# A change to a kernel

A Trainium2 kernel in Tile for eight cores. Each change is traced through the code before it is run; then its result is given, and at the end why.

## The inputs

From the reference program:

~~~python
kernel_name = 'mk_adj_resnorm_d2_adj_r2_de5e19'
_drawn_inputs = setup_float32
def setup_float32(seed: int=0):
    np.random.seed(seed)
    _w = jnp.asarray
    def _rec_inputs():
        import jax
        import jax.numpy as jnp
        _gk = jax.random.key(0)
        x = -9.806e-05 + 1 * jax.random.normal(jax.random.fold_in(_gk, 1), (2048, 64), jnp.float32)
        _a = jax.random.bernoulli(jax.random.fold_in(_gk, 2), 0.000976562, (2048, 2048))
        _af = _a.astype(jnp.float32)
        adj = _af
        return (x, adj)
    x, adj = _rec_inputs()
    def _L0_gnn_setup():
        import jax, jax.numpy as jnp
        import numpy as np
        N, D_IN, D_OUT = (4096, 64, 64)
        MAX_NEIGH = 100
        DECAY = 0.5
        key = jax.random.key(0)
        k1, k2, k3, k4 = jax.random.split(key, 4)
        stdv = 1.0 / np.sqrt(D_OUT)
        inputs = {'input': jax.random.normal(k1, (N, D_IN), dtype=jnp.float32), 'adj': jax.random.randint(k2, (N, N), 0, 2).astype(jnp.float32), 'weight': jax.random.uniform(k3, (D_IN, D_OUT), minval=-stdv, maxval=stdv, dtype=jnp.float32), 'bias': jax.random.uniform(k4, (D_OUT,), minval=-stdv, maxval=stdv, dtype=jnp.float32)}
        return inputs
    _L0_gnn_all = _L0_gnn_setup()
    _L0_gnn_in = {k: v for k, v in _L0_gnn_all.items() if k in ('weight', 'bias')}
    del _L0_gnn_all
    def _L1_gnn_setup():
        import jax, jax.numpy as jnp
        import numpy as np
        N, D_IN, D_OUT = (8192, 64, 64)
        AVG_DEG = 32.0
        L2_EPS = 1e-12
        key = jax.random.key(0)
        kx, ka, kw, kb = jax.random.split(key, 4)
        X = jax.random.normal(kx, (N, D_IN), dtype=jnp.float32)
        adj = (jax.random.uniform(ka, (N, N)) < AVG_DEG / N).astype(jnp.float32)
        bound = 1.0 / np.sqrt(2 * D_IN)
        W = jax.random.uniform(kw, (2 * D_IN, D_OUT), dtype=jnp.float32, minval=-bound, maxval=bound)
        b = jax.random.uniform(kb, (D_OUT,), dtype=jnp.float32, minval=-bound, maxval=bound)
        return {'X': X, 'adj': adj, 'W': W, 'b': b}
    _L1_gnn_all = _L1_gnn_setup()
    _L1_gnn_in = {k: v for k, v in _L1_gnn_all.items() if k in ('W', 'b')}
    del _L1_gnn_all
    return {'x': x, 'adj': adj, 'L0_gnn_weight': _L0_gnn_in['weight'], 'L0_gnn_bias': _L0_gnn_in['bias'], 'L1_gnn_W': _L1_gnn_in['W'], 'L1_gnn_b': _L1_gnn_in['b']}
def setup_float32(seed=0):
    import zlib
    import numpy as np
    out = dict(_drawn_inputs(seed))
    spreads = {}
    factors = {'L1_gnn_b': 3.942}
    for name, (base, spread) in spreads.items():
        noise = np.random.default_rng([zlib.crc32(name.encode()), seed]).standard_normal(out[name].shape)
        drawn = base * np.exp(spread * noise) if base else spread * noise
        out[name] = jnp.asarray(drawn.astype(out[name].dtype))
    for name, factor in factors.items():
        out[name] = (out[name] * factor).astype(out[name].dtype)
    return out
def setup_inputs():
    return {k: jnp.asarray(v).astype(jnp.bfloat16) for k, v in setup_float32(0).items()}
~~~

## The kernel

This version passes the check below.

~~~python
from concourse import bass, mybir
BF = mybir.dt.bfloat16
F32 = mybir.dt.float32
I16 = mybir.dt.int16
ALU = mybir.AluOpType
ACT = mybir.ActivationFunctionType
ENG = mybir.EngineType
def input_shard_spec():
    return {"adj": (("core_a", "core_b", "hbm"), None)}
def kernel(tc, ins, outs):
    nc = tc.nc
    with tc.sbuf_pool(name="sb", bufs=1) as sb, tc.psum_pool(name="ps", bufs=1) as ps:
        with tc.manual_schedule(engines={ENG.PE, ENG.Activation, ENG.DVE, ENG.SP, ENG.Pool}):
            body(tc, nc, ins, outs, sb, ps)
def body(tc, nc, ins, outs, sb, ps):
    x, adj, w0, b0 = ins["x"], ins["adj"], ins["L0_gnn_weight"], ins["L0_gnn_bias"]
    w1, b1 = ins["L1_gnn_W"], ins["L1_gnn_b"]
    out = outs[0]
    V, S, G, T = nc.vector, nc.scalar, nc.gpsimd, nc.tensor
    one = lambda p, n: nc.const_aps.tensor(1.0, [p, n], BF)
    at = sb.tile([128, 16, 256], BF, name="at")
    for lo, hi in ((12, 16), (6, 12), (0, 6)):
        nc.sync.dma_start_transpose(out=at[:, lo:hi, :], in_=adj[:, 128 * lo:128 * hi])
    wz = sb.tile([128, 256], BF, name="wz")
    V.memset(wz[:], 0.0)
    xs = sb.tile([128, 16, 64], BF, name="xs")
    xo = sb.tile([128, 2, 64], BF, name="xo")
    nc.sync.dma_start(out=xs[:], in_=x[:, :].rearrange("(b p) d -> p b d", p=128))
    pid = nc.sync.partition_id()
    nc.sync.dma_start(out=xo[:], in_=x[bass.ds(pid * 256, 256), :].rearrange("(t p) d -> p t d", p=128))
    G.dma_start(out=wz[0:64, 0:128].rearrange("k (s o) -> k s o", s=2),
                        in_=w1[:, :].rearrange("(s k) o -> k s o", s=2))
    G.dma_start(out=wz[0:64, 128:192], in_=w0[:, :])
    ident = sb.tile([128, 128], BF, name="ident")
    V.memset(ident[:], 0.0)
    tri = sb.tile([128, 128], BF, name="tri")
    V.memset(tri[:], -128.0)
    rx = sb.tile([128, 2, 192], BF, name="rx")
    V.memset(rx[:], 0.0)
    for t in range(2):
        V.memset(rx[64 * t:64 * t + 64, t, 0:64], -1.0 / 64)
    eps1 = sb.tile([128, 1], F32, name="eps1")
    V.memset(eps1[:], 1e-5)
    def diag(ap, n, fill, op, base=0):
        G.affine_select(out=ap, in_=ap, compare_op=op, fill=fill, base=base, pattern=[[-1, n]], channel_multiplier=1)
    diag(ident[:], 128, 1.0, ALU.not_equal)
    diag(tri[:], 128, 0.0, ALU.is_ge)
    diag(tri[:], 128, 12800.0, ALU.not_equal)
    for t in range(2):
        diag(rx[64 * t:64 * t + 64, t, 0:64], 64, 63.0 / 64, ALU.not_equal)
    b0c = sb.tile([128, 1], BF, name="b0c")
    for h in range(2):
        G.dma_start(out=b0c[64 * h:64 * h + 64, :], in_=b0[:].unsqueeze(1))
    b0f = sb.tile([128, 1], F32, name="b0f")
    b1r = sb.tile([1, 64], BF, name="b1r")
    G.dma_start(out=b1r[:], in_=b1[:].unsqueeze(0))
    G.tensor_copy(b0f[:], b0c[:])
    wm = sb.tile([128, 1], F32, name="wm")
    S.activation(out=wm[:], in_=eps1[:], func=ACT.Sqrt)
    pw0 = ps.tile([128, 512], F32, name="pw0", tag="pv", bufs=5)
    def warm(n):
        for _ in range(n):
            T.matmul(pw0[:], lhsT=one(128, 128), rhs=one(128, 512), start=True, stop=True)
    warm(7)
    su = ps.tile([128, 512], F32, name="su", tag="su")
    m = sb.tile([128, 16, 256], BF, name="m")
    w = sb.tile([128, 16, 256], I16, name="w")
    def mask(lo, hi):
        V.tensor_scalar(out=m[:, lo:hi, :], in0=at[:, lo:hi, :], scalar1=0.0, scalar2=None, op0=ALU.not_equal)
    pS = ps.tile([128, 2, 16], F32, name="pS", tag="pG1")
    after = sb.tile([128, 2, 16], BF, name="after")
    def count(lo, hi):
        for b in range(hi - 1, max(lo, 1) - 1, -1):
            for t in range(2):
                T.matmul(pS[:, t, 0:b], lhsT=m[:, b, 128 * t:128 * t + 128], rhs=one(128, b),
                         start=(b == 15 and t == 0), stop=(b == 1), skip_group_check=True)
        hi = min(hi, 15)
        V.tensor_scalar(out=after[:, :, lo:hi], in0=pS[:, :, lo:hi], scalar1=-128.0, scalar2=None, op0=ALU.mult)
    def spread(ap, b):
        for t in range(2):
            T.matmul(ap[:, 128 * t:128 * t + 128], lhsT=after[:, t, b:b + 1].to_broadcast([128, 128]), rhs=ident[:],
                     start=False, stop=True, skip_group_check=True)
    def own(b0_):
        pv = ps.tile([128, 2, 256], F32, name="pv", tag="pv", bufs=5)
        for k in range(2):
            T.matmul(pv[:, k, :], lhsT=tri[:], rhs=m[:, b0_ + k, :], start=(k == 0), stop=(b0_ + k == 15),
                     skip_group_check=True)
        return pv, b0_
    def carry(pvb):
        pv, b0_ = pvb
        for k in (1, 0):
            if b0_ + k < 15:
                spread(pv[:, k, :], b0_ + k)
        return pvb
    def evac(pvb, eng, k0=0, k1=2):
        pv, b0_ = pvb
        if eng is S:
            S.activation(out=w[:, b0_ + k0:b0_ + k1, :], in_=pv[:, k0:k1, :], func=ACT.Relu)
        else:
            V.tensor_scalar(out=w[:, b0_ + k0:b0_ + k1, :], in0=pv[:, k0:k1, :], scalar1=0.0, scalar2=None,
                            op0=ALU.max)
    def agg(t, bs):
        for b in bs:
            for h in range(2):
                T.matmul(pG[t][h * 64:(h + 1) * 64, :], lhsT=xs[:, b + h, :],
                         rhs=w[:, b + h, 128 * t:128 * t + 128].bitcast(BF),
                         start=(b == 14), stop=(b == 0), tile_position=(0, 64 * h))
    mask(14, 16)
    mask(12, 14)
    count(14, 16)
    c14 = own(14)
    cc2 = sb.tile([128, 2, 64], BF, name="cc2")
    S.copy(out=cc2[:], in_=rx[:, 0, 0:64].unsqueeze(1).to_broadcast([128, 2, 64]))
    T.matmul(su[:, 256:384], lhsT=cc2[:].rearrange("k a b -> k (a b)"), rhs=wz[:, 0:128], start=True, stop=True)
    T.matmul(su[:, 384:448], lhsT=wz[:, 128:256], rhs=ident[:, 0:64], start=True, stop=True)
    w0t = sb.tile([128, 2, 64], BF, name="w0t")
    S.copy(out=w0t[:], in_=su[:, 384:448].unsqueeze(1).to_broadcast([128, 2, 64]))
    for t in range(2):
        S.copy(out=rx[64 * t:64 * t + 64, t, 64:192], in_=su[64 * t:64 * t + 64, 256:384])
    count(12, 14)
    c12 = own(12)
    carry(c14)
    T.matmul(su[:, 0:192], lhsT=w0t[:].rearrange("k a b -> k (a b)"), rhs=rx[:, 0, :], start=True, stop=True)
    rg = sb.tile([128, 192], BF, name="rg")
    evac(c14, S)
    evac(carry(c12), S)
    S.copy(out=rg[:], in_=su[:, 0:192])
    mask(8, 12)
    mask(6, 8)
    count(6, 12)
    c10 = own(10)
    c8 = own(8)
    evac(carry(c10), S)
    evac(carry(c8), S)
    c6 = own(6)
    mask(2, 6)
    mask(0, 2)
    carry(c6)
    count(0, 6)
    evac(c6, V)
    c4 = own(4)
    c2 = own(2)
    evac(carry(c4), S)
    evac(carry(c2), V)
    px = su[:, 192:256].bitcast(BF)
    T.transpose(px, xo[:].rearrange("p t d -> p (t d)"), ident[:])
    xt = sb.tile([128, 128], BF, name="xt")
    V.tensor_scalar(out=xt[:], in0=px, scalar1=b0f[:], scalar2=None, op0=ALU.add)
    for b in (1, 0):
        lb = ps.tile([128, 256], F32, name=f"l{b}", tag="pv", bufs=5)
        T.matmul(lb[:], lhsT=tri[:], rhs=m[:, b, :], start=True, stop=False, skip_group_check=True)
        spread(lb[:], b)
        S.activation(out=w[:, b, :], in_=lb[:], func=ACT.Relu)
    pG = [ps.tile([128, 128], F32, name=f"pG{t}", tag=f"pG{t}") for t in range(2)]
    for t in range(2):
        agg(t, range(14, -1, -2))
    U = [ps.tile([128, 192], F32, name=f"U{t}", tag="pv", bufs=5) for t in range(2)]
    gt = [sb.tile([128, 128], BF, name=f"gt{t}") for t in range(2)]
    for t in range(2):
        S.activation(out=gt[t][:], in_=pG[t][:], func=ACT.Copy, scale=float(2 ** 27))
        T.matmul(U[t][:], lhsT=xt[:], rhs=rx[:, t, :], start=True, stop=False)
    for t in range(2):
        T.matmul(U[t][:], lhsT=gt[t][:], rhs=rg[:], start=False, stop=True)
    Z = [ps.tile([128, 64], F32, name=f"Z{t}", tag="pv", bufs=5) for t in range(2)]
    pB = ps.tile([128, 64], F32, name="pB", tag="pv", bufs=5)
    T.matmul(pB[:], lhsT=one(1, 128), rhs=b1r[:], start=True, stop=True)
    pD = ps.tile([128, 2], F32, name="pD", tag="su")
    def degrees(bs):
        for t in range(2):
            for b in bs:
                T.matmul(pD[:, t:t + 1], lhsT=at[:, b, t * 128:(t + 1) * 128], rhs=one(128, 1),
                         start=(t == 0 and b == 0), stop=(b == 15), skip_group_check=True)
    degrees(range(16))
    junk = sb.tile([128, 2, 64], F32, name="junk")
    pair = lambda nm: sb.tile([128, 2], F32, name=nm)
    deg, fl, rd = pair("deg"), pair("fl"), pair("rd")
    mine = [sb.tile([128, 64], BF, name=f"mine{t}") for t in range(2)]
    ss0 = [sb.tile([128, 1], F32, name=f"ss{t}") for t in range(2)]
    r = [sb.tile([128, 1], F32, name=f"r{t}") for t in range(2)]
    for t in range(2):
        S.activation(out=junk[:, t, :], in_=U[t][:, 0:64], func=ACT.Square, accum_out=ss0[t][:])
        S.activation(out=r[t][:], in_=ss0[t][:], func=ACT.Sqrt, scale=1.0 / 64, bias=eps1[:])
        V.reciprocal(r[t][:], r[t][:])
        if t == 0:
            V.tensor_scalar(out=mine[0][:], in0=U[0][:, 128:192], scalar1=r[0][:], scalar2=None, op0=ALU.mult)
    b1b = sb.tile([128, 64], F32, name="b1b")
    V.tensor_copy(b1b[:], pB[:])
    S.activation(out=mine[1][:], in_=U[1][:, 128:192], func=ACT.Copy, scale=r[1][:])
    every = [sb.tile([128, 8, 64], BF, name=f"every{t}") for t in range(2)]
    with tc.collective(replica_groups=[list(range(8))], shared_outs=[every[0][:], every[1][:]], sems=2) as cc:
        for t in range(2):
            cc.remote_dma_broadcast_einops(every[t][:], mine[t][:], remote_sem=cc.sems[t], repeat="R p f -> S p R f")
        for t in range(2):
            cc.wait_inc(cc.sems[t], 16, acquire=[every[t][:]])
    wide = lambda nm, dt: [sb.tile([128, 64], dt, name=f"{nm}{t}") for t in range(2)]
    x1, sx, sxx, al, nsx = wide("x1", F32), pair("sx"), pair("sxx"), pair("al"), pair("nsx")
    for t in range(2):
        S.activation(out=x1[t][:], in_=U[t][:, 0:64], func=ACT.Copy, scale=r[t][:], accum_out=sx[:, t:t + 1])
        S.activation(out=junk[:, t, :], in_=x1[t][:], func=ACT.Square, accum_out=sxx[:, t:t + 1])
    Q, Qb = wide("Q", F32), wide("Qb", BF)
    V.tensor_scalar(out=deg[:], in0=pD[:], scalar1=1.0, scalar2=1.0, op0=ALU.add, op1=ALU.max)
    V.tensor_tensor(out=rd[:, 0:1], in0=deg[:, 0:1], in1=r[0][:], op=ALU.mult)
    V.tensor_tensor(out=rd[:, 1:2], in0=deg[:, 1:2], in1=r[1][:], op=ALU.mult)
    for t in range(2):
        V.scalar_tensor_tensor(out=Q[t][:], in0=b1b[:], scalar=deg[:, t:t + 1], in1=mine[t][:], op0=ALU.mult,
                               op1=ALU.add)
    for t in range(2):
        V.scalar_tensor_tensor(out=Qb[t][:], in0=U[t][:, 64:128], scalar=rd[:, t:t + 1], in1=Q[t][:], op0=ALU.mult,
                               op1=ALU.add)
    for e in range(2):
        for t in range(2):
            for b in range(e, 16, 2):
                T.matmul(Z[t][:], lhsT=at[:, b, t * 128:(t + 1) * 128], rhs=every[e][:, b // 2, :], start=(b == 0),
                         stop=(b == 15))
        if e == 0:
            for t in range(2):
                T.matmul(Z[t][:], lhsT=ident[:], rhs=Qb[t][:], start=False, stop=False)
    sxm = pair("sxm")
    V.tensor_scalar(out=sxm[:], in0=sx[:], scalar1=1.0 / 64, scalar2=None, op0=ALU.mult)
    V.tensor_scalar(out=nsx[:], in0=sx[:], scalar1=-1.0 / 2048, scalar2=None, op0=ALU.mult)
    V.tensor_tensor(out=al[:], in0=sx[:], in1=sxm[:], op=ALU.mult)
    V.tensor_scalar(out=sxx[:], in0=sxx[:], scalar1=64e-5, scalar2=None, op0=ALU.add)
    V.tensor_tensor(out=al[:], in0=sxx[:], in1=al[:], op=ALU.subtract)
    V.scalar_tensor_tensor(out=fl[:], in0=deg[:], scalar=1e-24 / 64, in1=deg[:], op0=ALU.mult, op1=ALU.mult)
    o, u, fin, j1, j2 = wide("o", F32), wide("u", F32), wide("fin", BF), wide("j1", F32), wide("j2", F32)
    so, s2, p2, sm, n, som, A, B, mean, g = [pair(k) for k in (
        "so", "s2", "p2", "sm", "n", "som", "A", "B", "mean", "g")]
    rs = [sb.tile([128, 1], F32, name=f"rs{t}") for t in range(2)]
    full = [sb.tile([32, 8, 256], BF, name=f"full{t}") for t in range(2)]
    def square_sum(t):
        V.scalar_tensor_tensor(out=j1[t][:], in0=o[t][:], scalar=1.0 / 64, in1=o[t][:], op0=ALU.mult, op1=ALU.mult,
                               accum_out=s2[:, t:t + 1])
    def cross_sum(t):
        V.scalar_tensor_tensor(out=j2[t][:], in0=o[t][:], scalar=1.0 / 32, in1=x1[t][:], op0=ALU.mult, op1=ALU.mult,
                               accum_out=p2[:, t:t + 1])
    for t in range(2):
        S.activation(out=o[t][:], in_=Z[t][:], func=ACT.Relu, accum_out=so[:, t:t + 1])
    S.activation(out=g[:], in_=so[:], func=ACT.Square, scale=1.0 / 64)
    square_sum(0)
    cross_sum(0)
    square_sum(1)
    V.tensor_tensor(out=B[:], in0=so[:], in1=nsx[:], op=ALU.mult)
    V.tensor_tensor(out=sm[:], in0=s2[:], in1=fl[:], op=ALU.max)
    S.activation(out=n[:], in_=sm[:], func=ACT.Sqrt, scale=64.0)
    cross_sum(1)
    V.tensor_tensor(out=g[:], in0=s2[:], in1=g[:], op=ALU.subtract)
    V.tensor_tensor(out=A[:], in0=sm[:], in1=al[:], op=ALU.mult)
    V.tensor_tensor(out=B[:], in0=B[:], in1=p2[:], op=ALU.add)
    V.tensor_tensor(out=A[:], in0=A[:], in1=g[:], op=ALU.add)
    for t in range(2):
        S.activation(out=rs[t][:], in_=n[:, t:t + 1], func=ACT.Sqrt, scale=B[:, t:t + 1], bias=A[:, t:t + 1])
    V.tensor_scalar(out=som[:], in0=so[:], scalar1=1.0 / 64, scalar2=None, op0=ALU.mult)
    V.tensor_tensor(out=mean[:], in0=n[:], in1=sxm[:], op=ALU.mult)
    V.scalar_tensor_tensor(out=u[0][:], in0=x1[0][:], scalar=n[:, 0:1], in1=o[0][:], op0=ALU.mult, op1=ALU.add)
    V.tensor_tensor(out=mean[:], in0=mean[:], in1=som[:], op=ALU.add)
    V.scalar_tensor_tensor(out=u[1][:], in0=x1[1][:], scalar=n[:, 1:2], in1=o[1][:], op0=ALU.mult, op1=ALU.add)
    V.reciprocal(rs[0][:], rs[0][:])
    def finish(t):
        V.tensor_scalar(out=fin[t][:], in0=u[t][:], scalar1=mean[:, t:t + 1], scalar2=rs[t][:], op0=ALU.subtract,
                        op1=ALU.mult)
    finish(0)
    V.reciprocal(rs[1][:], rs[1][:])
    finish(1)
    out_v = out[:, :].rearrange("(r t q k) d -> t q r (k d)", r=8, t=2, q=32)
    with tc.collective(replica_groups=[list(range(8))], shared_outs=[full[0][:], full[1][:]], sems=2) as cc:
        for t in range(2):
            cc.remote_dma_broadcast_einops(full[t][:], fin[t][:], remote_sem=cc.sems[t],
                                           repeat="R (q k) d -> S q R (k d)", sizes={"k": 4})
        for t in range(2):
            cc.wait_inc(cc.sems[t], 16, acquire=[full[t][:]])
    for t in range(2):
        nc.sync.dma_start(out=out_v[t], in_=full[t][:])
~~~

## The check

Each version is built for the chip and then run in the instruction-level simulator with its race detector on. The run must end, and the outputs must be finite and agree with the reference within bounds. A version can fail by a data race, a semaphore race, a deadlock, NaN or inf, wrong values, a read of memory that it has not written, or a refusal by the build. The simulator fills memory that was never written with NaN and refuses most reads of bytes that still belong to an earlier tile. Tile gives a tile its slot at its first write; tiles of one tag take their slots in the order in which the code first writes them, while other ready work may be reordered; a deadlock over slots is found when the kernel is built. The race detector takes semaphore waits and drains, with what follows from them, as order. Queue order serves between TensorE's matmuls and transposes, except in the row-tile case below; on another engine it does not order a compute instruction's write after an earlier compute instruction's read, whatever the distance. It also counts as data races, when nothing orders them, two engines on one PSUM bank and 32-partition quadrant, reads included; two matmuls from different row tiles of one tiling mode into one bank and quadrant; and two Pool instructions in which different Q7 cores both read or both write the same 16 partitions, the cores being counted from each operand's start partition. A wait on an engine's compute instruction covers its earlier compute instructions. Most reads of SBUF or PSUM bytes last written under another tensor's name are refused, padding included.

## Change 1, to the kernel above

~~~diff
--- before.py
+++ after.py
@@ -52,8 +52,8 @@
     for h in range(2):
         G.dma_start(out=b0c[64 * h:64 * h + 64, :], in_=b0[:].unsqueeze(1))
     b0f = sb.tile([128, 1], F32, name="b0f")
-    b1r = sb.tile([1, 64], BF, name="b1r")
-    G.dma_start(out=b1r[:], in_=b1[:].unsqueeze(0))
+    b1b = sb.tile([128, 64], BF, name="b1b")
+    G.dma_start(out=b1b[:], in_=b1[:].unsqueeze(0).to_broadcast([128, 64]))
     G.tensor_copy(b0f[:], b0c[:])
     wm = sb.tile([128, 1], F32, name="wm")
     S.activation(out=wm[:], in_=eps1[:], func=ACT.Sqrt)
@@ -159,11 +159,8 @@
     for t in range(2):
         S.activation(out=gt[t][:], in_=pG[t][:], func=ACT.Copy, scale=float(2 ** 27))
         T.matmul(U[t][:], lhsT=xt[:], rhs=rx[:, t, :], start=True, stop=False)
-    for t in range(2):
         T.matmul(U[t][:], lhsT=gt[t][:], rhs=rg[:], start=False, stop=True)
     Z = [ps.tile([128, 64], F32, name=f"Z{t}", tag="pv", bufs=5) for t in range(2)]
-    pB = ps.tile([128, 64], F32, name="pB", tag="pv", bufs=5)
-    T.matmul(pB[:], lhsT=one(1, 128), rhs=b1r[:], start=True, stop=True)
     pD = ps.tile([128, 2], F32, name="pD", tag="su")
     def degrees(bs):
         for t in range(2):
@@ -173,93 +170,87 @@
     degrees(range(16))
     junk = sb.tile([128, 2, 64], F32, name="junk")
     pair = lambda nm: sb.tile([128, 2], F32, name=nm)
-    deg, fl, rd = pair("deg"), pair("fl"), pair("rd")
-    mine = [sb.tile([128, 64], BF, name=f"mine{t}") for t in range(2)]
-    ss0 = [sb.tile([128, 1], F32, name=f"ss{t}") for t in range(2)]
-    r = [sb.tile([128, 1], F32, name=f"r{t}") for t in range(2)]
-    for t in range(2):
-        S.activation(out=junk[:, t, :], in_=U[t][:, 0:64], func=ACT.Square, accum_out=ss0[t][:])
-        S.activation(out=r[t][:], in_=ss0[t][:], func=ACT.Sqrt, scale=1.0 / 64, bias=eps1[:])
+    wide = lambda nm, dt: [sb.tile([128, 64], dt, name=f"{nm}{t}") for t in range(2)]
+    cols = lambda nm: [sb.tile([128, 1], F32, name=f"{nm}{t}") for t in range(2)]
+    mine, P, Qb = wide("mine", BF), wide("P", F32), wide("Qb", BF)
+    ss, r, r2 = cols("ss"), cols("r"), cols("r2")
+    for t in range(2):
+        S.activation(out=junk[:, t, :], in_=U[t][:, 0:64], func=ACT.Square, accum_out=ss[t][:])
+        S.activation(out=r[t][:], in_=ss[t][:], func=ACT.Sqrt, scale=1.0 / 64, bias=eps1[:])
         V.reciprocal(r[t][:], r[t][:])
-        if t == 0:
-            V.tensor_scalar(out=mine[0][:], in0=U[0][:, 128:192], scalar1=r[0][:], scalar2=None, op0=ALU.mult)
-    b1b = sb.tile([128, 64], F32, name="b1b")
-    V.tensor_copy(b1b[:], pB[:])
-    S.activation(out=mine[1][:], in_=U[1][:, 128:192], func=ACT.Copy, scale=r[1][:])
+    S.activation(out=mine[0][:], in_=U[0][:, 128:192], func=ACT.Copy, scale=r[0][:])
+    V.tensor_scalar(out=mine[1][:], in0=U[1][:, 128:192], scalar1=r[1][:], scalar2=None, op0=ALU.mult)
     every = [sb.tile([128, 8, 64], BF, name=f"every{t}") for t in range(2)]
     with tc.collective(replica_groups=[list(range(8))], shared_outs=[every[0][:], every[1][:]], sems=2) as cc:
         for t in range(2):
             cc.remote_dma_broadcast_einops(every[t][:], mine[t][:], remote_sem=cc.sems[t], repeat="R p f -> S p R f")
         for t in range(2):
             cc.wait_inc(cc.sems[t], 16, acquire=[every[t][:]])
-    wide = lambda nm, dt: [sb.tile([128, 64], dt, name=f"{nm}{t}") for t in range(2)]
-    x1, sx, sxx, al, nsx = wide("x1", F32), pair("sx"), pair("sxx"), pair("al"), pair("nsx")
-    for t in range(2):
-        S.activation(out=x1[t][:], in_=U[t][:, 0:64], func=ACT.Copy, scale=r[t][:], accum_out=sx[:, t:t + 1])
-        S.activation(out=junk[:, t, :], in_=x1[t][:], func=ACT.Square, accum_out=sxx[:, t:t + 1])
-    Q, Qb = wide("Q", F32), wide("Qb", BF)
+    x1, al, fl, fla, deg = wide("x1", F32), cols("al"), cols("fl"), cols("fla"), pair("deg")
+    for t in range(2):
+        V.scalar_tensor_tensor(out=P[t][:], in0=U[t][:, 64:128], scalar=r[t][:], in1=b1b[:], op0=ALU.mult, op1=ALU.add)
+        S.activation(out=x1[t][:], in_=U[t][:, 0:64], func=ACT.Copy, scale=r[t][:])
     V.tensor_scalar(out=deg[:], in0=pD[:], scalar1=1.0, scalar2=1.0, op0=ALU.add, op1=ALU.max)
-    V.tensor_tensor(out=rd[:, 0:1], in0=deg[:, 0:1], in1=r[0][:], op=ALU.mult)
-    V.tensor_tensor(out=rd[:, 1:2], in0=deg[:, 1:2], in1=r[1][:], op=ALU.mult)
-    for t in range(2):
-        V.scalar_tensor_tensor(out=Q[t][:], in0=b1b[:], scalar=deg[:, t:t + 1], in1=mine[t][:], op0=ALU.mult,
+    for t in range(2):
+        V.scalar_tensor_tensor(out=Qb[t][:], in0=P[t][:], scalar=deg[:, t:t + 1], in1=mine[t][:], op0=ALU.mult,
                                op1=ALU.add)
     for t in range(2):
-        V.scalar_tensor_tensor(out=Qb[t][:], in0=U[t][:, 64:128], scalar=rd[:, t:t + 1], in1=Q[t][:], op0=ALU.mult,
-                               op1=ALU.add)
+        V.tensor_tensor(out=r2[t][:], in0=r[t][:], in1=r[t][:], op=ALU.mult)
+        V.tensor_scalar(out=fl[t][:], in0=deg[:, t:t + 1], scalar1=1e-24 / 64, scalar2=deg[:, t:t + 1], op0=ALU.mult,
+                        op1=ALU.mult)
+        V.tensor_scalar(out=al[t][:], in0=ss[t][:], scalar1=r2[t][:], scalar2=64e-5, op0=ALU.mult, op1=ALU.add)
+    for t in range(2):
+        V.tensor_tensor(out=fla[t][:], in0=fl[t][:], in1=al[t][:], op=ALU.mult)
+    for t in range(2):
+        T.matmul(Z[t][:], lhsT=ident[:], rhs=Qb[t][:], start=True, stop=False)
     for e in range(2):
         for t in range(2):
             for b in range(e, 16, 2):
-                T.matmul(Z[t][:], lhsT=at[:, b, t * 128:(t + 1) * 128], rhs=every[e][:, b // 2, :], start=(b == 0),
+                T.matmul(Z[t][:], lhsT=at[:, b, t * 128:(t + 1) * 128], rhs=every[e][:, b // 2, :], start=False,
                          stop=(b == 15))
-        if e == 0:
-            for t in range(2):
-                T.matmul(Z[t][:], lhsT=ident[:], rhs=Qb[t][:], start=False, stop=False)
-    sxm = pair("sxm")
-    V.tensor_scalar(out=sxm[:], in0=sx[:], scalar1=1.0 / 64, scalar2=None, op0=ALU.mult)
-    V.tensor_scalar(out=nsx[:], in0=sx[:], scalar1=-1.0 / 2048, scalar2=None, op0=ALU.mult)
-    V.tensor_tensor(out=al[:], in0=sx[:], in1=sxm[:], op=ALU.mult)
-    V.tensor_scalar(out=sxx[:], in0=sxx[:], scalar1=64e-5, scalar2=None, op0=ALU.add)
-    V.tensor_tensor(out=al[:], in0=sxx[:], in1=al[:], op=ALU.subtract)
-    V.scalar_tensor_tensor(out=fl[:], in0=deg[:], scalar=1e-24 / 64, in1=deg[:], op0=ALU.mult, op1=ALU.mult)
     o, u, fin, j1, j2 = wide("o", F32), wide("u", F32), wide("fin", BF), wide("j1", F32), wide("j2", F32)
-    so, s2, p2, sm, n, som, A, B, mean, g = [pair(k) for k in (
-        "so", "s2", "p2", "sm", "n", "som", "A", "B", "mean", "g")]
-    rs = [sb.tile([128, 1], F32, name=f"rs{t}") for t in range(2)]
+    so, g, s2, p2, sm, n, A, a1, mean, rs = [cols(k) for k in (
+        "so", "g", "s2", "p2", "sm", "n", "A", "a1", "mean", "rs")]
     full = [sb.tile([32, 8, 256], BF, name=f"full{t}") for t in range(2)]
     def square_sum(t):
         V.scalar_tensor_tensor(out=j1[t][:], in0=o[t][:], scalar=1.0 / 64, in1=o[t][:], op0=ALU.mult, op1=ALU.mult,
-                               accum_out=s2[:, t:t + 1])
+                               accum_out=s2[t][:])
     def cross_sum(t):
         V.scalar_tensor_tensor(out=j2[t][:], in0=o[t][:], scalar=1.0 / 32, in1=x1[t][:], op0=ALU.mult, op1=ALU.mult,
-                               accum_out=p2[:, t:t + 1])
-    for t in range(2):
-        S.activation(out=o[t][:], in_=Z[t][:], func=ACT.Relu, accum_out=so[:, t:t + 1])
-    S.activation(out=g[:], in_=so[:], func=ACT.Square, scale=1.0 / 64)
+                               accum_out=p2[t][:])
+    def norm(t):
+        V.tensor_scalar(out=sm[t][:], in0=s2[t][:], scalar1=fl[t][:], scalar2=None, op0=ALU.max)
+        V.tensor_scalar(out=a1[t][:], in0=s2[t][:], scalar1=al[t][:], scalar2=fla[t][:], op0=ALU.mult, op1=ALU.max)
+    def var(t):
+        V.tensor_scalar(out=A[t][:], in0=a1[t][:], scalar1=s2[t][:], scalar2=g[t][:], op0=ALU.add, op1=ALU.subtract)
+    def combine(t):
+        V.scalar_tensor_tensor(out=u[t][:], in0=x1[t][:], scalar=n[t][:], in1=o[t][:], op0=ALU.mult, op1=ALU.add)
+    def finish(t):
+        V.tensor_scalar(out=fin[t][:], in0=u[t][:], scalar1=mean[t][:], scalar2=rs[t][:], op0=ALU.subtract,
+                        op1=ALU.mult)
+    for t in range(2):
+        S.activation(out=o[t][:], in_=Z[t][:], func=ACT.Relu, accum_out=so[t][:])
+    for t in range(2):
+        S.activation(out=g[t][:], in_=so[t][:], func=ACT.Square, scale=1.0 / 64)
+    for t in range(2):
+        S.activation(out=n[t][:], in_=sm[t][:], func=ACT.Sqrt, scale=64.0)
+    for t in range(2):
+        S.activation(out=rs[t][:], in_=n[t][:], func=ACT.Sqrt, scale=p2[t][:], bias=A[t][:])
     square_sum(0)
     cross_sum(0)
     square_sum(1)
-    V.tensor_tensor(out=B[:], in0=so[:], in1=nsx[:], op=ALU.mult)
-    V.tensor_tensor(out=sm[:], in0=s2[:], in1=fl[:], op=ALU.max)
-    S.activation(out=n[:], in_=sm[:], func=ACT.Sqrt, scale=64.0)
+    norm(0)
+    norm(1)
+    var(0)
+    var(1)
     cross_sum(1)
-    V.tensor_tensor(out=g[:], in0=s2[:], in1=g[:], op=ALU.subtract)
-    V.tensor_tensor(out=A[:], in0=sm[:], in1=al[:], op=ALU.mult)
-    V.tensor_tensor(out=B[:], in0=B[:], in1=p2[:], op=ALU.add)
-    V.tensor_tensor(out=A[:], in0=A[:], in1=g[:], op=ALU.add)
-    for t in range(2):
-        S.activation(out=rs[t][:], in_=n[:, t:t + 1], func=ACT.Sqrt, scale=B[:, t:t + 1], bias=A[:, t:t + 1])
-    V.tensor_scalar(out=som[:], in0=so[:], scalar1=1.0 / 64, scalar2=None, op0=ALU.mult)
-    V.tensor_tensor(out=mean[:], in0=n[:], in1=sxm[:], op=ALU.mult)
-    V.scalar_tensor_tensor(out=u[0][:], in0=x1[0][:], scalar=n[:, 0:1], in1=o[0][:], op0=ALU.mult, op1=ALU.add)
-    V.tensor_tensor(out=mean[:], in0=mean[:], in1=som[:], op=ALU.add)
-    V.scalar_tensor_tensor(out=u[1][:], in0=x1[1][:], scalar=n[:, 1:2], in1=o[1][:], op0=ALU.mult, op1=ALU.add)
+    for t in range(2):
+        V.tensor_scalar(out=mean[t][:], in0=so[t][:], scalar1=1.0 / 64, scalar2=None, op0=ALU.mult)
+    combine(0)
+    combine(1)
     V.reciprocal(rs[0][:], rs[0][:])
-    def finish(t):
-        V.tensor_scalar(out=fin[t][:], in0=u[t][:], scalar1=mean[:, t:t + 1], scalar2=rs[t][:], op0=ALU.subtract,
-                        op1=ALU.mult)
+    V.reciprocal(rs[1][:], rs[1][:])
     finish(0)
-    V.reciprocal(rs[1][:], rs[1][:])
     finish(1)
     out_v = out[:, :].rearrange("(r t q k) d -> t q r (k d)", r=8, t=2, q=32)
     with tc.collective(replica_groups=[list(range(8))], shared_outs=[full[0][:], full[1][:]], sems=2) as cc:
~~~

### Trace

1. The diff, hunk by hunk.
 - `b1r` [1,64] becomes `b1b` [128,64] BF, filled by a broadcast DMA on `G`.
 - The two `U[t]` matmuls of each t join one loop. `pB` (tag `pv`) and its matmul go.
 - `deg`, `fl`, `rd`, `ss0`, `r`, `rs` and the statistics move from [128,2] pairs to [128,1] lists made by `cols`. The engines of `mine[0]` and `mine[1]` swap.
 - `x1` loses its `accum_out`; `sx`, `sxx`, `sxm`, `nsx` go. New names are `P`, `r2` and `fla`.
 - `Z[t]` now begins with the `ident`×`Qb` matmul with `start=True`; the `at` matmuls all use `start=False`.
 - The tail is reordered: the `S` instructions for `o`, `g`, `n`, `rs` stand in one group, followed by the `V` instructions `square_sum`, `cross_sum`, `norm`, `var`, `mean`, `combine`, `reciprocal`, `finish`.

2. `b1b`. `G.dma_start(out=b1b[:], in_=b1[:].unsqueeze(0).to_broadcast([128, 64]))` has a source step of 0 over 128 rows and 128 partitions of destination. Is a repeating source allowed? The Trainium skill, in "DMA: Bandwidth & Descriptors", lets a source repeat and forbids it only of a destination. Source and destination are both BF, so there is no cast. All 128×64 elements are written before `P[t]` reads them as `in1`.

3. The `U` loop. For t=0: `gt[0]` from `pG[0]`, then `U[0]` with `start=True`, then `U[0]` with `start=False`. For t=1 the same on `U[1]`. Each `U` tile pads to a bank of its own, so one group's clear cannot touch the other. `gt[t]` is written by `S` before its matmul in code order.

4. Slots of tag `pv`. Tags `su`, `pG0`, `pG1` take one bank each and `pv` five, making eight. First writes run `pw0`, c14, c12, c10, c8, c6, c4, c2, `l1`, `l0`, `U0`, `U1`, `Z0`, `Z1`. Counting from 0, `U0` is the 11th and takes the place of c8 or another freed tile, and `Z0`, `Z1` follow. Does removing `pB` leave a cycle? The last five are `l0`, `U0`, `U1`, `Z0`, `Z1`; `Z1` needs only tiles up to `l1` released, and those are read by the `Relu` evacuations that precede `agg`. No cycle arises.

5. `Z` accumulation. `T.matmul(Z[t][:], lhsT=ident[:], rhs=Qb[t][:], start=True, stop=False)` is first for each t, followed by 16 matmuls with `start=False`: e=0 gives b=0,2,…,14, e=1 gives b=1,3,…,15, and b=15 carries `stop`. Bits are cleared once per bank and every later matmul adds onto columns 0..63, already set. The sum is `Qb` plus the 16 products.

6. Engine readers of `U`. `mine[0]` is on `S` from `U[0]`, `mine[1]` on `V` from `U[1]`; then `V` reads `U[t][:, 64:128]` for `P[t]` and `S` reads `U[t][:, 0:64]` for `x1[t]`, the same bank. Could the two readers collide? These are accesses to one tile by two engines, which Tile puts in series on a bank. That part holds. `P[t]` has one PSUM tensor input and one SBUF input, as VectorE allows.

7. Algebra without `sx`. Does dropping the mean of `x1` alter values? `rx[..., 0:64]` holds 63/64 on the diagonal and -1/64 elsewhere, and `rg` columns 0:64 come from `w0t` times that block, so the 64 columns of `U[:, 0:64]` sum to about zero, up to BF rounding. The removed terms `n*sxm`, `so*nsx` and `sx*sxm` are therefore near zero. `al = ss*r2 + 64e-5` equals the old `sxx + 64e-5`. `max(s2,fl)*al = max(s2*al, fl*al)` since `al`>0, which is `a1` with `fla`. `A = a1 + s2 - g` matches the old sum. `Qb = (U*r + b1b)*deg + mine` matches the old `Q` route. Values agree in intent.

8. Operand types. `fl` uses an immediate and one pointer; `al`, `a1`, `A` use two F32 pointers each. `rs` takes `scale=p2[t][:]` and `bias=A[t][:]`, both F32 [128,1]. These are legal forms.

9. The tail, in code order. The helper functions `norm`, `var` and the rest are only defined above; their instructions appear at the calls. Order of the calls:
 - `S` writes `o[0]`, `o[1]`, `so[0]`, `so[1]`, then `g[0]`, `g[1]`.
 - `S.activation(out=n[t][:], in_=sm[t][:], func=ACT.Sqrt, scale=64.0)` for t=0,1 reads `sm[0]`, `sm[1]`.
 - `S.activation(out=rs[t][:], in_=n[t][:], ..., scale=p2[t][:], bias=A[t][:])` reads `p2` and `A`.
 - Only after that come `square_sum(0)`, `cross_sum(0)`, `square_sum(1)`, `norm(0)`, ….

 Who writes `sm[0]` before its read? The only writer is `norm`: `V.tensor_scalar(out=sm[t][:], ...)`, whose first call is `norm(0)`, after the read. `p2[t]` is written only by `cross_sum`, and `A[t]` only by `var`, both after the read too. Each name is a fresh `cols` tile with one writer.

10. Could the later write still be the one that feeds the read? Dependencies come from each tile's access history as the instructions are traced, in code order. When the `n[0]` instruction is traced, `sm[0]` has no earlier write, so no RAW edge exists; the later `norm(0)` write gets a WAR edge behind the read. The `V` queue is then held behind the `S` read rather than the reverse. In the version before, `V.tensor_tensor(out=sm[:], ...)` stood above the `n` line, `cross_sum(1)` and both `A` writes above the `rs` line; those RAW waits are what the move removed.

11. So the read of `sm[0]` meets bytes that nothing has written under that name, and a tile gets its slot at its first write, which has not come. This holds on every schedule. How `manual_schedule` treats such a read is not printed; the lines give no order in which the read follows the write.

12. Weighing. Steps 2 to 8 close. The fault of steps 9 to 11 is certain and met at the first `n` activation; NaN from unfilled memory would only be its consequence. The expected failure is a read of `sm[0]`, then `p2` and `A`, before any write.

Verdict before the run: it reads memory that it has not written, or goes out of bounds (chance of passing: 4 in 100).

### Result

The version read memory that it had not written, or went out of bounds.

~~~text
concourse.bass_interp.WorkerFailure: Worker process crashed during simulation: 1 (exit code 1), 2 (exit code 1), 3 (exit code 1), 4 (exit code 1), 5 (exit code 1), 6 (exit code 1), 7 (exit code 1), 8 (exit code 1)
Worker 1 raised RuntimeError: Attempt to read data for sbuf tensor sm0_464 (id: 69) accessed memory that's uninitialized
(The other workers' errors are in this exception's `raised`, and on stderr.)
~~~

## Trying a fix

Steps 9 to 11 found it: `sm0_464` (id 69) in worker 1's error is `sm[0]`, read by the `n` loop above `norm(0)`. The `rs` loop has the same slip with `p2` and `A`. Both loops must follow their writers.

~~~diff
--- before.py
+++ after.py
@@ -233,8 +233,4 @@
     for t in range(2):
         S.activation(out=g[t][:], in_=so[t][:], func=ACT.Square, scale=1.0 / 64)
-    for t in range(2):
-        S.activation(out=n[t][:], in_=sm[t][:], func=ACT.Sqrt, scale=64.0)
-    for t in range(2):
-        S.activation(out=rs[t][:], in_=n[t][:], func=ACT.Sqrt, scale=p2[t][:], bias=A[t][:])
     square_sum(0)
     cross_sum(0)
@@ -242,7 +238,11 @@
     norm(0)
     norm(1)
+    for t in range(2):
+        S.activation(out=n[t][:], in_=sm[t][:], func=ACT.Sqrt, scale=64.0)
     var(0)
     var(1)
     cross_sum(1)
+    for t in range(2):
+        S.activation(out=rs[t][:], in_=n[t][:], func=ACT.Sqrt, scale=p2[t][:], bias=A[t][:])
     for t in range(2):
         V.tensor_scalar(out=mean[t][:], in0=so[t][:], scalar1=1.0 / 64, scalar2=None, op0=ALU.mult)
~~~

Each `n[t]` now follows `norm(t)`, and each `rs[t]` follows `var(t)` and `cross_sum(t)`, so Tile records the missing waits. Each engine's own instruction order stays as it was, no tile is added, and the waits between `V` and `S` form no cycle. What remains is a hidden fault in values, since the mean of `x1` is dropped, or a race reported late; the algebra makes the first unlikely. Chance of passing: 88 in 100.

The patched version passed the check.

The pass confirms that the calls in this order satisfy the check; the patched version was not run on a chip. The patch cures the fault and adds only the waits that the data needs. It gives up the single printed group of `S` loops, while each engine's own order stays. The `n` loop could also stand after `var(1)`, and `rs[0]` alone before `cross_sum(1)`. No run tested either moved loop alone.

## Why change 1 failed

Of writes, a read in straight code waits by default only for those traced before it, and the check refuses most reads of bytes that no write has reached. Before the change, call order protected these lines: every write of the operands was traced above the square root that used it.

On a chip the square root would take whatever SBUF held, since `norm` waits for it and not the reverse; `n`, `rs` and the output would be wrong. The dataflow in the code settles this (not run).

The trace in hindsight. The verdict before the run was right, and by the real cause. Step 9 decided it by listing writers against readers in call order rather than definition order; step 10 explained the missing wait.

Step 4 is loose in "`U0` is the 11th and takes the place of c8 or another freed tile": counted from 0, `pw0` is 0, c14 to c2 are 1 to 7, `l1` is 8 and `l0` is 9, so `U0` is 10, the eleventh, and with five slots used in turn it would follow c6, at 5. Its "`Z1` needs only tiles up to `l1` released" holds: `Z1` is 13 and `l1` is 8. Its "read by the `Relu` evacuations" is false for three of those tiles: `V` evacuates c6 and c2 with `ALU.max`, and nothing reads `pw0`.

Three smaller steps are false in part and do not touch the verdict. In step 1, `deg` stays a [128,2] pair, `rd` is dropped, `ss0`, `r` and `rs` were [128,1] lists already, and `a1` is a new name too. In step 7, the block of `rx` holds -1/64 off the diagonal only in rows 64t to 64t+63; its other rows hold 0, and the columns still sum to about zero. In step 8, `al` takes one pointer, `r2[t][:]`, and the immediate `64e-5`; `a1` and `A` take two pointers.

The pass of the patched version settles the doubts on slots, the broadcast load and the dropped sums for the simulator.

To carry over. When instructions are regrouped by engine and helper functions are involved, place each write at the helper's call, not its definition, and check that each read stands below the calls that write the bytes it needs.
